# A change to a kernel

A Trainium2 kernel in raw Bass. Each change is traced through the code before it is run; then its result is given, and at the end why.

## The kernel

This version passes the check below. Parts that the changes do not touch are left out, as marked.

~~~python
from contextlib import ExitStack
import concourse.bass as bass
from concourse import mybir
ALU = mybir.AluOpType
ACT = mybir.ActivationFunctionType
AX = mybir.AxisListType
F32 = mybir.dt.float32
F32R = mybir.dt.float32r
BF16 = mybir.dt.bfloat16
U32 = mybir.dt.uint32
P = 128
EPS = 1e-5
TAKEN = 1e30
TOP = 2
def at_least(eng, sem, n):
    if n > 0:
        eng.wait_ge(sem, n)
def gated_block(nc, x, xT, ctxT, small, wqk, sguT, sdT, wguT, wdT, out):
    NB, L, N = x.shape
    C = ctxT.shape[1]
    D = wqk.shape[3]
    E = wguT.shape[0]
    I = sdT.shape[0]
    LT, NT, CT = L // P, N // P, C // P
    KI = [P, P, I - 2 * P]
    IT = len(KI)
    TT = NB * LT
    TOK = TT * P
    ROW = N // 2 + 2
    DST, WT = N // 2, N // 2 + 1
    GU = 2 * I + E
    REG = P + TOK
    NE = (TOK * TOP + (P - 1) * E) // P
    SLOTS = 4
    NQ = (NE + 2) // SLOTS + 1
    last_b = NB - 1
    HOT = 9
    ORDER = [IT - 1] + list(range(IT - 1))
    Z_BANK = [4, 5, 2, 3]
    DOWN_BANK = [6, 7, 0, 1]
    LAST_K = IT - 1
    xg = nc.dram_tensor("xg", (E * REG + P, ROW), U32, kind="Internal").ap()
    z = nc.dram_tensor("z", (TOP * TOK + NE * P, N), BF16, kind="Internal").ap()
    with ExitStack() as ctx:
        def sb(name, shape, dt=F32):
            return ctx.enter_context(nc.sbuf_tensor(name, shape, dt))
        def sem(name):
            return ctx.enter_context(nc.semaphore(name))
        bank = [ctx.enter_context(nc.psum_tensor(f"bank{i}", [P, 512], F32)) for i in range(8)]
# ... lines 50 to 52 left out
        bq_sb, bk_sb, g_sb = small_sb[:, 0:1], small_sb[:, 1:2], small_sb[:, 2:4]
# ... lines 54 to 74 left out
        nmx = sb("nmx", [P, LT])
        den = sb("den", [P, LT])
        rden = sb("rden", [P, LT])
# ... lines 78 to 89 left out
        before = sb("before", [P, E, LT])
# ... lines 91 to 110 left out
        KP = NT // 2
        wgu_lo = sb("wgu_lo", [P, KP, E, 2 * I], BF16)
        top = -(-nc.sbuf_base // 32) * 32
        def place(items, start):
            made = []
            for name, shape, dt in items:
                start = -(-start // 32) * 32
                made.append(nc.alloc_sbuf_tensor_at(name, shape, dt, offset=start))
                n = 1
                for d in shape[1:]:
                    n *= d
                start += n * (2 if dt == BF16 else 4)
            assert start <= nc.sbuf_usable_end, (start, nc.sbuf_usable_end)
            return made, start
# ... lines 125 to 134 left out
        (xT_raw, cx, wqk_sb, q_hi, q_lo, k_hi, k_lo, prob, xT_hi, xT_lo, probT_hi, probT_lo, lnr2), _end = place((
            ("xT_raw", [P, NT, L], F32), ("cx", [P, CT, L], F32), ("wqk_sb", [P, CT, 2, D], F32),
            ("q_hi", [P, L], F32R), ("q_lo", [P, L], F32R), ("k_hi", [P, L], F32R), ("k_lo", [P, L], F32R),
            ("prob", [P, LT, L], F32), ("xT_hi", [P, NT, L], F32R), ("xT_lo", [P, NT, L], F32R),
            ("probT_hi", [P, NT, L], F32R), ("probT_lo", [P, NT, L], F32R), ("lnr2", [P, LT, N], F32)), att)
# ... lines 140 to 160 left out
            ("digits", [P, NQ, 2 * SLOTS - 1], F32),
            ("big", [P, max(NE, TT), E], F32), ("big2", [P, NE, E], F32), ("limit", [P, NE], F32), ("over", [P, NE], F32)),
            held + SLOTS * ROW * 4)
        assert big_end <= _end
        xtb = xt[:].rearrange("p s r -> p (s r)").bitcast(BF16).rearrange("p (s r) -> p s r", s=SLOTS)
        lnb_rows = [v[:].rearrange("p j r -> p (j r)").bitcast(BF16).rearrange("p (j r) -> p j r", j=LT)[:, :, 0:N] for v in lnb]
        def wgu(k, e, lo, n):
            return wgu_lo[:, k, e, lo:lo + n] if k < KP else wgu_hi[:, k - KP, e, lo:lo + n]
        s = {n: sem(n) for n in (
            "ctx_in ctx1_in w_in small_in sgu_in sd_in wgu_in wgu2_in wd_in const gates split_hi split_lo "
            "stat1 var1 rstd1 stat2 var2 rstd2 coef ln2 proj qhi qlo t2 lnThi lnTlo xThi xTlo probT probTlo eng nmax expd rden prb tp "
            "xmm x1 base lgcopy lgT lgshift rexp pick order weight rank place placed scat rowsb rowsb2 sgate sup sigd hid hhi hlo dm shared "
            "sent packed xT_in padrows padout tabs cxt xev cgu csig ch ct cev cy yev dchain pchain hot zsum comb outd").split()}
        s_xl = [sem(f"xt_in{i}") for i in range(SLOTS)]
        s_yd = [sem(f"y_out{i}") for i in range(SLOTS)]
        s_za = [sem(f"za_in{b}") for b in range(NB)]
        s_zb = [sem(f"zb_in{i}") for i in range(TT // 2)]
        X_IN = [sem(f"x_in{b}") for b in range(NB)]
        def sup_at(b, c):
            return {(last_b, 0): IT * last_b, (last_b - 1, 2): IT * last_b + 1}.get((b, c), IT * b + c + 1)
        def gate_bank(b, c):
            if b == last_b:
                return bank[2 if c == 1 else 0]
            return bank[0 if c == 1 else 2]
        def up_bank(b, c):
            return bank[1 if c == 1 or (b == last_b - 1 and c == 2) else 3]
        def down_bank(b, j):
            return bank[DOWN_BANK[j] if b == last_b else 6 + j % 2]
        def lnT(b):
            return (probT_hi, probT_lo) if b == last_b else (lnT_hi, lnT_lo)
        def logit_bank(b):
            return bank[{last_b: 4, last_b - 1: 1}.get(b, 7)]
        def rank_bank(b):
            return bank[{last_b: 5, last_b - 1: 0}.get(b, 6)]
        QK_BANK = 0
        energy_bank = lambda b, j: bank[4 + j] if b == 0 else bank[j % 2]
        turn_bank = lambda first, j: bank[(2 if first else 4) + j % 2]
        hot = wgu_lo[:, 0, 0, 0:512]
        CONSTS = 18 + 2 * SLOTS - 1
        block = ctx.enter_context(nc.Block())
        @block.sync
        def _(sp):
            def load_x(b):
                sp.dma_start(acc[:, LT * b:LT * (b + 1), :], x[b].rearrange("(j p) n -> p j n", p=P)).then_inc(X_IN[b], 16)
            def load_ctx(b):
                dst, done = (cx1, "ctx1_in") if b == 1 else (cx, "ctx_in")
                sp.dma_start(dst[:], ctxT[b].rearrange("(k p) l -> p k l", p=P)).then_inc(s[done], 16)
            def load_xT(b):
                sp.dma_start(xT_raw[:], xT[b].rearrange("(k p) l -> p k l", p=P)).then_inc(s["xT_in"], 16)
            load_ctx(0)
            sp.dma_start(wqk_sb[:], wqk).then_inc(s["w_in"], 16)
            load_xT(0)
            load_ctx(1)
            load_x(0)
            sp.dma_start(sgu_raw[:], sguT.rearrange("(k p) i -> p k i", p=P)).then_inc(s["sgu_in"], 16)
            for k in range(IT):
                sp.dma_start(sd_raw[0:KI[k], k, :], sdT[k * P:k * P + KI[k], :]).then_inc(s["sd_in"], 16)
            sp.wait_ge(s["padrows"], 1)
            for e in range(E + 1):
                sp.dma_start(xg[e * REG:e * REG + P, :], padr[:]).then_inc(s["padout"], 16)
            for b in range(1, NB):
                if b > 1:
                    sp.wait_ge(s["proj"], 2 * b)
                    load_ctx(b)
                sp.wait_ge(s["xThi"], b)
                sp.wait_ge(s["xTlo"], b)
                load_xT(b)
                load_x(b)
            sp.wait_ge(s["padout"], 16 * (E + 1))
            sp.wait_ge(s["scat"], 16 * TOP * TT)
            sp.wait_ge(s["tabs"], 1)
            sp.wait_ge(s["t2"], TT)
            def load_tile(u, slot_, free):
                if free is not None:
                    sp.wait_ge(s["xev"], free)
                row = sp.value_load(erow[0:1, u:u + 1], min_val=0, max_val=E * REG)
                sp.dma_start(xt[:, slot_, :], xg[bass.ds(row, P), :]).then_inc(s_xl[slot_], 16)
# ... lines 238 to 246 left out
            def load_za(b):
                sp.dma_start(za[:, LT * b:LT * (b + 1)], zt[0, :, LT * b:LT * (b + 1)]).then_inc(s_za[b], 16)
# ... lines 249 to 265 left out
        def _(pool):
# ... lines 267 to 274 left out
            nc.gpsimd.tensor_copy(identb[:], ident[:]).then_inc(s["const"], 1)
            def iota(t, pattern, base, mult=0):
                nc.gpsimd.iota(t, pattern, base=base, channel_multiplier=mult,
                               allow_small_or_imprecise_dtypes=True).then_inc(s["const"], 1)
# ... lines 279 to 295 left out
            def link(ins):
                chain[0] += 1
                ins.then_inc(s["pchain"], 1)
                pool.wait_ge(s["pchain"], chain[0])
            def gate(c):
                return tg[:, c:c + 1].to_broadcast([P, LT])
            def factor1(b):
                pool.wait_ge(s["var1"], b + 1)
                link(nc.gpsimd.tensor_tensor(rs[0][:], ve[0][:], half[:], ALU.pow))
                nc.gpsimd.tensor_tensor(rs[0][:], rs[0][:], gate(0), ALU.mult).then_inc(s["rstd1"], 1)
            def factors2(b):
                pool.wait_ge(s["var2"], b + 1)
                nc.gpsimd.tensor_tensor(rs[1][:], ve[1][:], half[:], ALU.pow).then_inc(s["rstd2"], 1)
                pool.wait_ge(s["rstd2"], b + 1)
                if b:
                    pool.wait_ge(s["base"], LT * b)
                link(nc.gpsimd.tensor_tensor(grow[:], rs[1][:], gate(1), ALU.mult))
                link(nc.gpsimd.tensor_tensor(grow[:], grow[:], ones[:, 0:LT], ALU.add))
                link(nc.gpsimd.tensor_tensor(drop[:], rs[1][:], gate(2), ALU.mult))
                nc.gpsimd.tensor_tensor(drop[:], drop[:], mv[1][:, :, 0], ALU.mult).then_inc(s["coef"], 1)
            def x_low(b):
                pool.wait_ge(s["xThi"], b + 1)
                at_least(pool, s["xmm"], LT * b)
                nc.gpsimd.tensor_tensor(xT_lo[:], xT_raw[:], xT_hi[:].bitcast(F32), ALU.subtract).then_inc(s["xTlo"], 1)
            pool.wait_ge(s["xT_in"], 16)
            nc.gpsimd.tensor_copy(xT_hi[:], xT_raw[:]).then_inc(s["xThi"], 1)
# ... lines 322 to 325 left out
            nc.gpsimd.tensor_tensor(sgu_lo[:], sgu_raw[:], sgu_hi[:].bitcast(F32), ALU.subtract).then_inc(s["split_lo"], 1)
            for k in range(KP):
                pool.dma_start(wgu_lo[:, k], wguT[:, k * P:(k + 1) * P, :].rearrange("e p i -> p e i")).then_inc(s["wgu_in"], 16)
            def down_low():
                for k in range(IT):
                    pool.wait_ge(s["split_hi"], 2 + k)
                    nc.gpsimd.tensor_tensor(sd_lo[0:KI[k], k, :], sd_raw[0:KI[k], k, :], sd_hi[0:KI[k], k, :].bitcast(F32),
                                            ALU.subtract).then_inc(s["split_lo"], 1)
            def hidden_low(b, c):
                n = IT * b + c
                m = KI[ORDER[c]]
                pool.wait_ge(s["hhi"], n + 1)
                nc.gpsimd.tensor_tensor(hT_lo[0:m, ORDER[c], :], sig[0:m, n % 2, :], hT_hi[0:m, ORDER[c], :].bitcast(F32),
                                        ALU.subtract).then_inc(s["hlo"], 1)
            def scatter(b, c):
                pool.wait_ge(s["order"], TOP * (b + 1))
                pool.wait_ge(s["placed"], b + 1)
                pool.wait_ge(s["weight"], b + 1)
                link(nc.gpsimd.tensor_copy(lnb[c][:].bitcast(F32)[:, :, WT], cwg[:, c, :]))
                pool.wait_ge(s[("rowsb", "rowsb2")[c]], b + 1)
                for j in range(LT):
                    nc.gpsimd.indirect_dma_start(
                        out=xg, out_offset=bass.IndirectOffsetOnAxis(ap=slot[:, c, j:j + 1], axis=0),
                        in_=lnb[c][:, j, :], in_offset=None).then_inc(s["scat"], 16)
            def rows_copy(b):
                pool.wait_ge(s["ln2"], LT * (b + 1))
                if b:
                    pool.wait_ge(s["scat"], 16 * TOP * LT * b)
                nc.gpsimd.tensor_copy(lnb_rows[0], lnr2[:]).then_inc(s["rowsb"], 1)
# ... lines 355 to 374 left out
            rows_copy(b)
            pool.wait_ge(s["xTlo"], NB)
            pool.wait_ge(s["eng"], TT)
            pool.wait_ge(s["tp"], TT)
            for k in range(KP, NT):
                pool.dma_start(wgu_hi[:, k - KP], wguT[:, k * P:(k + 1) * P, :].rearrange("e p i -> p e i")).then_inc(s["wgu2_in"], 16)
            scatter(b, 0)
            factors2(last_b)
            scatter(b, 1)
            pool.wait_ge(s["xmm"], TT)
            for k in range(IT):
                pool.dma_start(wd_sb[0:KI[k], k], wdT[:, k * P:k * P + KI[k], :].rearrange("e p n -> p e n")).then_inc(s["wd_in"], 16)
            rows_copy(last_b)
            scatter(last_b, 0)
            scatter(last_b, 1)
            def send(u, r):
                pool.wait_ge(s["yev"], u + 1)
                nc.gpsimd.indirect_dma_start(
                    out=z, out_offset=bass.IndirectOffsetOnAxis(ap=dest[:, u:u + 1], axis=0),
                    in_=ysb[:, r, :], in_offset=None).then_inc(s_yd[r], 16)
# ... lines 395 to 397 left out
        def _(pe):
            def turn(src, dst):
                for k in range(NT):
                    mm = pe.transpose(dst[:, k * P:(k + 1) * P], src[:, k * P:(k + 1) * P], ident[:])
                return mm
            def three(dst, a_hi, a_lo, b_hi, b_lo, first, last_):
                pe.matmul(dst, a_lo, b_hi, start=first, stop=False)
                pe.matmul(dst, a_hi, b_lo, start=False, stop=False)
                return pe.matmul(dst, a_hi, b_hi, start=False, stop=last_)
            def project(b, n):
                if b == 1:
                    pe.wait_ge(s["ctx1_in"], 16)
                else:
                    pe.wait_ge(s["ctx_in"], 16 * max(b, 1))
                if b == 1:
                    pe.wait_ge(s["qlo"], n + 1)
                elif b:
                    pe.wait_ge(s["hid"], IT * (b - 2) + 2)
                for k in range(CT):
                    mm = pe.matmul(bank[QK_BANK + n][:, :], wqk_sb[:, k, n, :], (cx1 if b == 1 else cx)[:, k, :], start=(k == 0), stop=(k == CT - 1))
                mm.then_inc(s["proj"], 1)
            def energy(b, j):
                if b == 0 or j < 2:
                    pe.wait_ge(s["qlo"], 2 * (b + 1))
                else:
                    pe.wait_ge(s["expd"], LT * b + j - 1)
                tok = slice(j * P, (j + 1) * P)
                three(energy_bank(b, j)[:, :], q_hi[:, tok], q_lo[:, tok], k_hi[:], k_lo[:], True, True).then_inc(s["eng"], 1)
            def turn_prob(b, j):
                pe.wait_ge(s["prb"], LT * b + j + 1)
                if j >= 2:
                    pe.wait_ge(s["probTlo"], LT * b + j - 1)
                elif b:
                    pe.wait_ge(s["lnTlo"], LT * (b - 1) + j + 3)
                turn(prob[:, j], turn_bank(b == 0, j)).then_inc(s["tp"], 1)
            def mix(b, rows=range(LT)):
                pe.wait_ge(s["probTlo"], LT * (b + 1))
                pe.wait_ge(s["xTlo"], b + 1)
                for j in rows:
                    if j >= 2:
                        pe.wait_ge(s["x1"], LT * b + j - 1)
                    elif b == last_b:
                        pe.wait_ge(s["shared"], LT * (b - 2) + j + 3)
                    elif b:
                        pe.wait_ge(s["place"], b)
                    for k in range(NT):
                        mm = three(bank[6 + j % 2][:, :], xT_hi[:, k, j * P:(j + 1) * P], xT_lo[:, k, j * P:(j + 1) * P],
                                   probT_hi[:, k, :], probT_lo[:, k, :], k == 0, k == NT - 1)
                    mm.then_inc(s["xmm"], 1)
            def turn_ln2(b, j):
                pe.wait_ge(s["ln2"], LT * b + j + 1)
                if j >= 2:
                    pe.wait_ge(s["lnTlo"], LT * b + j - 1)
                else:
                    pe.wait_ge(s["probTlo"], LT * b + j + 3)
                turn(lnr2[:, j], turn_bank(False, j)).then_inc(s["t2"], 1)
            def turn_logits(b):
                pe.wait_ge(s["lgcopy"], b + 1)
                if b == last_b:
                    pe.wait_ge(s["lnTlo"], TT)
                elif b == last_b - 1:
                    pe.wait_ge(s["expd"], TT)
                elif b:
                    pe.wait_ge(s["shared"], LT * b)
                else:
                    pe.wait_ge(s["x1"], LT)
                for j in range(LT):
                    mm = pe.transpose(logit_bank(b)[:, j * E:(j + 1) * E], lgT[:, j * P:(j + 1) * P], ident[0:E, 0:E])
                mm.then_inc(s["lgT"], 1)
            def rank(b):
                pe.wait_ge(s["pick"], b + 1)
                sel = picked[:].rearrange("p j e -> p (j e)")
                pe.matmul(rank_bank(b)[:, 0:LT * E], tri[:], sel, start=True, stop=True)
                pe.matmul(rank_bank(b)[:, LT * E:2 * LT * E], ones[:], sel, start=True, stop=True).then_inc(s["rank"], 1)
            def wide_shared(b, c, half_, ks=range(NT)):
                row = ORDER[c]
                m = KI[row] + (E if half_ and row == IT - 1 else 0)
# ... lines 475 to 485 left out
                if ks[-1] == NT - 1:
                    mm.then_inc(s[("sgate", "sup")[half_]], 1)
            def wide_free(b, c, half_):
                n = IT * b + c
                if b == last_b and c == 2:
                    pe.wait_ge(*((s["sigd"], IT * b + 1) if half_ == 0 else (s["hid"], IT * b + 1)))
                elif b == last_b and c == 1:
                    pe.wait_ge(*((s["sigd"], IT * b) if half_ == 0 else (s["hid"], IT * b)))
                elif b == last_b:
                    pe.wait_ge(s["hid"], IT * (b - 1) + 2 - half_)
                elif b == last_b - 1 and c == 2:
                    pe.wait_ge(s["hid"], n if half_ else n - 1)
                elif b == last_b - 1 and c == 1:
                    pe.wait_ge(s["place"], b + 1)
                elif c == 0:
                    at_least(pe, s["hid"], IT * b)
                elif c == 1:
                    pe.wait_ge(s["expd"], LT * (b + 2))
                else:
                    pe.wait_ge(s["hid"], IT * b + 1)
            def down(b, j, parts=range(IT)):
                dst = down_bank(b, j)
                if b == 0 and j == 0:
                    pe.wait_ge(s["split_lo"], 1 + IT)
                if parts[0] == 0:
                    if b == last_b:
                        pe.wait_ge(*((s["yev"], NE) if j < 2 else (s["ch"], NE)))
                    elif j >= 2:
                        pe.wait_ge(s["shared"], LT * b + j - 1)
# ... lines 515 to 519 left out
                    k = ORDER[c]
                    m = KI[k]
                    mm = three(dst[:, :], hT_hi[0:m, k, tok], hT_lo[0:m, k, tok],
                               sd_hi[0:m, k, :], sd_lo[0:m, k, :], c == 0, c == IT - 1 and b < last_b)
                if parts[-1] == IT - 1 and b < last_b:
                    mm.then_inc(s["dm"], 1)
            pe.wait_ge(s["hot"], 1)
            for _ in range(HOT):
                pe.matmul(bank[7][:, :], hot[:, 0:P], hot, start=True, stop=True)
            pe.wait_ge(s["w_in"], 16)
            project(0, 0)
            project(0, 1)
            pe.wait_ge(s["qhi"], 2)
            pe.wait_ge(s["qlo"], 1)
            for j in range(2):
                tok = slice(j * P, (j + 1) * P)
                pe.matmul(energy_bank(0, j)[:, :], q_lo[:, tok], k_hi[:], start=True, stop=False)
                pe.matmul(energy_bank(0, j)[:, :], q_hi[:, tok], k_hi[:], start=False, stop=False)
            pe.wait_ge(s["qlo"], 2)
            for j in range(2):
                tok = slice(j * P, (j + 1) * P)
                pe.matmul(energy_bank(0, j)[:, :], q_hi[:, tok], k_lo[:], start=False, stop=True).then_inc(s["eng"], 1)
            energy(0, 2)
            energy(0, 3)
            project(1, 0)
            pe.wait_ge(s["const"], CONSTS)
            for j in range(LT):
                turn_prob(0, j)
            project(1, 1)
            for b in range(last_b - 1):
                mix(b)
                if b == 0:
                    energy(1, 0)
                    energy(1, 1)
                    energy(1, 2)
                    turn_ln2(0, 0)
                    turn_ln2(0, 1)
                    energy(1, 3)
# ... lines 558 to 635 left out
            def experts(q):
                w = pe.value_load(epack_i[0:1, q:q + 1], min_val=0, max_val=E ** (2 * SLOTS - 1) - 1)
                return [(w // E ** i) % E for i in range(2 * SLOTS - 1)]
            def rows_in(u, r, q):
                pe.wait_ge(s_xl[r], 16 * (q + 1))
                at_least(pe, s["xev"], u)
                for k in range(NT):
                    mm = pe.transpose(bankXT[:, k * P:(k + 1) * P], xtb[:, r, k * P:(k + 1) * P], identb[:])
                mm.then_inc(s["cxt"], 1)
            def wide(u, v, e):
                if u == 1:
                    pe.wait_ge(s["hid"], IT * NB)
                pe.wait_ge(s["xev"], u + 1)
                at_least(pe, s["ch"], u - 1)
                for half_ in range(2):
                    for k in range(NT):
                        mm = pe.matmul(bank[2 * v + half_][:, 0:I], xTb[:, v, k, :], wgu(k, bass.ds(e, 1), half_ * I, I),
                                       start=(k == 0), stop=(k == NT - 1))
                mm.then_inc(s["cgu"], 1)
            def turn_hidden(u, v):
                pe.wait_ge(s["ch"], u + 1)
                at_least(pe, s["cev"], u)
                for k in range(IT):
                    mm = pe.transpose(bankHT[:, k * P:(k + 1) * P], hrow[:, v, k * P:(k + 1) * P], identb[:])
                mm.then_inc(s["ct"], 1)
            def narrow(u, v, e):
                if u == 0:
                    pe.wait_ge(s["shared"], LT * last_b)
                pe.wait_ge(s["cev"], u + 1)
                at_least(pe, s["yev"], u - 1)
                for k in range(IT):
                    mm = pe.matmul(bank[6 + v][:, :], hTb[0:KI[k], v, k, :], wd_sb[0:KI[k], k, bass.ds(e, 1), :],
                                   start=(k == 0), stop=(k == IT - 1))
                mm.then_inc(s["cy"], 1)
            def step(q, r, ids):
                u = SLOTS * q + r
                if 2 <= u <= NE + 1:
                    turn_hidden(u - 2, r % 2)
                if u >= 3:
                    narrow(u - 3, (r - 3) % 2, ids[r])
                if u + 1 < NE:
                    rows_in(u + 1, (r + 1) % SLOTS, q + 1 if r == SLOTS - 1 else q)
                if u < NE:
                    wide(u, r % 2, ids[r + SLOTS - 1])
# ... lines 680 to 689 left out
            pe.wait_ge(s["wgu2_in"], 16 * (NT - KP))
            pe.wait_ge(s["wd_in"], 16 * IT)
            ids = experts(0)
            for u in range(NE + 3):
# ... lines 694 to 699 left out
            def routed(t):
                pe.wait_ge(s_za[t // LT], 16)
                pe.wait_ge(s_zb[t // 2], 16)
                at_least(pe, s["comb"], t - len(Z_BANK) + 1)
                dst = bank[Z_BANK[t % len(Z_BANK)]]
                pe.matmul(dst[:, :], identb[:], za[:, t, :], start=True, stop=False)
                pe.matmul(dst[:, :], identb[:], zb[:, t, :], start=False, stop=True).then_inc(s["zsum"], 1)
            def routed_last(j):
                t = LT * last_b + j
                dst = down_bank(last_b, j)
                pe.wait_ge(s_za[last_b], 16)
                pe.wait_ge(s_zb[t // 2], 16)
                pe.matmul(dst[:, :], identb[:], za[:, t, :], start=False, stop=False)
                pe.matmul(dst[:, :], identb[:], zb[:, t, :], start=False, stop=True).then_inc(s["dm"], 1)
            for j in (2, 3, 0, 1):
                down(last_b, j)
# ... lines 716 to 720 left out
        def _(act):
            def leave(dst, src, done):
                act.copy(dst, src[:, :].rearrange("p (k l) -> p k l", k=NT)).then_inc(s[done], 1)
            def qk(b):
                at_least(act, s["eng"], LT * b)
                for n, (dst, bias) in enumerate(((q_hi, bq_sb), (k_hi, bk_sb))):
                    act.wait_ge(s["proj"], 2 * b + n + 1)
                    act.activation(dst[:], bank[QK_BANK + n][:, :], ACT.Identity, bias=bias).then_inc(s["qhi"], 1)
            def x_high(b):
                act.wait_ge(s["xT_in"], 16 * (b + 1))
                at_least(act, s["xmm"], LT * b)
                act.copy(xT_hi[:], xT_raw[:]).then_inc(s["xThi"], 1)
            def soft(b, j):
                act.wait_ge(s["nmax"], LT * b + j + 1)
                at_least(act, s["tp"], LT * b)
                act.activation(prob[:, j, :], energy_bank(b, j)[:, :], ACT.Exp, bias=nmx[:, j:j + 1],
                               accum_out=den[:, j:j + 1]).then_inc(s["expd"], 1)
            def normalise(b, j):
                act.wait_ge(s["rden"], LT * b + j + 1)
                act.activation(prob[:, j, :], prob[:, j, :], ACT.Identity, bias=less_mean[:],
                               scale=rden[:, j:j + 1]).then_inc(s["prb"], 1)
            def rows_again(b):
                act.wait_ge(s["ln2"], LT * (b + 1))
                at_least(act, s["scat"], 16 * TOP * LT * b)
                act.copy(lnb_rows[1], lnr2[:]).then_inc(s["rowsb2"], 1)
            def prob_high(b, j):
                at_least(act, s["xmm"], LT * b)
                act.wait_ge(s["tp"], LT * b + j + 1)
                leave(probT_hi[:, :, j * P:(j + 1) * P], turn_bank(b == 0, j), "probT")
            def ln2_high(b, j):
                if b == 0:
                    act.wait_ge(s["split_lo"], 1)
                if b == last_b:
                    act.wait_ge(s["xmm"], TT)
                else:
                    at_least(act, s["sup"], IT * b)
                act.wait_ge(s["t2"], LT * b + j + 1)
                leave(lnT(b)[0][:, :, j * P:(j + 1) * P], turn_bank(False, j), "lnThi")
            def gate_shared(b, c):
                n = IT * b + c
                m = KI[ORDER[c]]
                act.wait_ge(s["sgate"], n + 1)
                at_least(act, s["hlo"], n - 1)
                act.activation(sig[0:m, n % 2, :], gate_bank(b, c)[0:m, :], ACT.Sigmoid).then_inc(s["sigd"], 1)
            def hidden_high(b, c):
                n = IT * b + c
                m = KI[ORDER[c]]
                act.wait_ge(s["hid"], n + 1)
                at_least(act, s["dm"], LT * b)
                if n == 0:
                    act.wait_ge(s["split_lo"], 1 + IT)
                act.copy(hT_hi[0:m, ORDER[c], :], sig[0:m, n % 2, :]).then_inc(s["hhi"], 1)
            def logits_out(b):
                m = KI[IT - 1]
                act.wait_ge(s["sup"], sup_at(b, 0))
                at_least(act, s["lgT"], b)
                act.copy(lgT[:], up_bank(b, 0)[m:m + E, :]).then_inc(s["lgcopy"], 1)
            def add_ln2(b, j):
                act.wait_ge(s["coef"], b + 1)
                act.wait_ge(s["ln2"], LT * (b + 1))
                t = LT * b + j
                act.activation(acc[:, t, :], acc[:, t, :], ACT.Identity, bias=drop[:, j:j + 1],
                               scale=grow[:, j:j + 1]).then_inc(s["base"], 1)
            act.dma_start(small_sb[:], small).then_inc(s["small_in"], 16)
            act.wait_ge(s["small_in"], 16)
            act.activation(tg[:, 0:2], g_sb, ACT.Tanh).then_inc(s["gates"], 1)
            act.activation(tg[:, 2:3], g_sb[:, 1:2], ACT.Tanh, scale=-1.0).then_inc(s["gates"], 1)
            act.wait_ge(s["const"], CONSTS)
            act.activation(warm[:], less_mean[:], ACT.Exp)
            qk(0)
            soft(0, 0)
            soft(0, 1)
            normalise(0, 0)
            soft(0, 2)
            normalise(0, 1)
            soft(0, 3)
            for j in range(LT):
                prob_high(0, j)
            qk(1)
            act.wait_ge(s["sgu_in"], 16)
            act.copy(sgu_hi[:], sgu_raw[:]).then_inc(s["split_hi"], 1)
            act.wait_ge(s["sd_in"], 16 * IT)
            for k in range(IT):
                act.copy(sd_hi[0:KI[k], k, :], sd_raw[0:KI[k], k, :]).then_inc(s["split_hi"], 1)
            def choice_exp(b):
                act.wait_ge(s["lgshift"], 2 * (b + 1))
                at_least(act, s["weight"], b)
                act.activation(rexp_sb[:], shifted[:], ACT.Exp).then_inc(s["rexp"], 1)
            for b in range(last_b - 1):
                x_high(b + 1)
# ... lines 811 to 885 left out
            def sigmoid(u, v):
                act.wait_ge(s["cgu"], u + 1)
                at_least(act, s["ch"], u - 1)
                act.activation(sigc[:, v, :], bank[2 * v][:, 0:I], ACT.Sigmoid).then_inc(s["csig"], 1)
            def hidden_out(u, v):
                act.wait_ge(s["ct"], u + 1)
                at_least(act, s["cy"], u - 1)
                act.copy(hTb[:, v], bankHT[:, 0:IT * P].rearrange("p (k l) -> p k l", k=IT)).then_inc(s["cev"], 1)
            def step(q, r):
                u = SLOTS * q + r
                if 1 <= u <= NE:
                    sigmoid(u - 1, (r - 1) % 2)
                if 2 <= u <= NE + 1:
                    hidden_out(u - 2, r % 2)
# ... lines 900 to 902 left out
        def _(dve):
            V = nc.vector
            chain = [0]
            def link(ins):
                chain[0] += 1
                ins.then_inc(s["dchain"], 1)
                dve.wait_ge(s["dchain"], chain[0])
            def statistics(rows, n, b, j):
                link(V.bn_stats(out=st[n][:, j, :], in_=rows))
                V.bn_aggr(out=mv[n][:, j, :], in_=st[n][:, j, :]).then_inc(s[f"stat{n + 1}"], 1)
            def variance(n, b):
                dve.wait_ge(s[f"stat{n + 1}"], LT * (b + 1))
                V.tensor_scalar(ve[n][:], mv[n][:, :, 1], EPS, None, ALU.add).then_inc(s[f"var{n + 1}"], 1)
            def ln1_stats(b, j):
                dve.wait_ge(X_IN[b], 16)
                statistics(acc[:, LT * b + j, :], 0, b, j)
            def qk_low(b):
                for n, (dst, hi, bias) in enumerate(((q_lo, q_hi, bq_sb), (k_lo, k_hi, bk_sb))):
                    dve.wait_ge(s["qhi"], 2 * b + n + 1)
                    V.scalar_tensor_tensor(out=dst[:], in0=bank[QK_BANK + n][:, :], scalar=bias, in1=hi[:].bitcast(F32),
                                           op0=ALU.add, op1=ALU.subtract).then_inc(s["qlo"], 1)
            def row_max(b, j):
                dve.wait_ge(s["eng"], LT * b + j + 1)
                V.tensor_reduce(nmx[:, j:j + 1], energy_bank(b, j)[:, :], AX.X, ALU.max, negate=True).then_inc(s["nmax"], 1)
            def over_sum(b, j):
                dve.wait_ge(s["expd"], LT * b + j + 1)
                at_least(dve, s["prb"], LT * b)
                V.reciprocal(rden[:, j:j + 1], den[:, j:j + 1]).then_inc(s["rden"], 1)
            def centred(j):
                dve.wait_ge(s["rden"], j + 1)
                dve.wait_ge(s["prb"], j)
                V.tensor_scalar(prob[:, j, :], prob[:, j, :], rden[:, j:j + 1], -1.0 / N, ALU.mult, ALU.add).then_inc(s["prb"], 1)
            def residual(b, rows=range(LT)):
                dve.wait_ge(s["rstd1"], b + 1)
                early = 0 < b < last_b
                if early and rows[0] == 0:
                    ln1_stats(b + 1, 0)
                for j in rows:
                    t = LT * b + j
                    dve.wait_ge(s["xmm"], t + 1)
                    V.scalar_tensor_tensor(out=acc[:, t, :], in0=bank[6 + j % 2][:, :], scalar=rs[0][:, j:j + 1],
                                           in1=acc[:, t, :], op0=ALU.mult, op1=ALU.add).then_inc(s["x1"], 1)
                    dve.wait_ge(s["x1"], t + 1)
                    statistics(acc[:, t, :], 1, b, j)
                    if early and j + 1 < LT:
                        ln1_stats(b + 1, j + 1)
            def ln2_apply(b):
# ... lines 950 to 952 left out
                if b == 0:
                    row_max(1, 0)
                    row_max(1, 1)
                dve.wait_ge(s["rstd2"], b + 1)
                at_least(dve, s["t2"], LT * b)
                at_least(dve, s["rowsb"], b)
                at_least(dve, s["rowsb2"], b)
                for j in range(LT):
                    t = LT * b + j
                    V.tensor_scalar(lnr2[:, j, :], acc[:, t, :], mv[1][:, j, 0:1], rs[1][:, j:j + 1],
                                    ALU.subtract, ALU.mult).then_inc(s["ln2"], 1)
            def low(dst, hi, src, b, done_hi, done_lo, j):
                tok = slice(j * P, (j + 1) * P)
                dve.wait_ge(s[done_hi], LT * b + j + 1)
                V.tensor_tensor(dst[:, :, tok], src[:, :].rearrange("p (k l) -> p k l", k=NT),
                                hi[:, :, tok].bitcast(F32), ALU.subtract).then_inc(s[done_lo], 1)
            def prob_low(b, j):
                at_least(dve, s["xmm"], LT * b)
                low(probT_lo, probT_hi, turn_bank(b == 0, j), b, "probT", "probTlo", j)
            def ln2_low(b, j):
                if b < last_b:
                    at_least(dve, s["sup"], IT * b)
                if b == 0:
                    dve.wait_ge(s["split_lo"], 1)
                low(lnT(b)[1], lnT(b)[0], turn_bank(False, j), b, "lnThi", "lnTlo", j)
            def over_e(v):
                return v.rearrange("p (j a) -> p j a", a=1).to_broadcast([P, v.shape[1], E])
# ... lines 980 to 1002 left out
            def weights(b):
                dve.wait_ge(s["rexp"], b + 1)
                link(V.tensor_reduce(rv[0][:], rexp_sb[:, :, 0:E], AX.X, ALU.add))
                link(V.reciprocal(cwg[:, 0, :], rv[0][:]))
                V.tensor_tensor(cwg[:, 1, :], cwg[:, 0, :], rexp_sb[:, :, E], ALU.mult).then_inc(s["weight"], 1)
# ... lines 1008 to 1028 left out
            def tables_tiles():
                link(V.tensor_tensor(cnt[:], filled[:, 0:E], region0[:], ALU.subtract))
                link(V.tensor_tensor(ahead[:], filled[:, 1:E + 1], filled[:, 0:E], ALU.subtract))
                parts = big[:].rearrange("p t e -> p (t e)")[:, 0:E * TT].rearrange("p (e j) -> p e j", e=E)
                link(V.tensor_tensor(parts, cnt[:].rearrange("p (e a) -> p e a", a=1).to_broadcast([P, E, TT]),
                                     fill_at[:].rearrange("p (a j) -> p a j", a=1).to_broadcast([P, E, TT]), ALU.is_gt))
                link(V.tensor_reduce(ntile[:], parts, AX.X, ALU.add))
                link(V.tensor_tensor_scan(tend[:], ones[:, 0:E], ntile[:], 0.0, ALU.mult, ALU.add))
                link(V.tensor_scalar(skip[:], ntile[:], -float(P), float(REG), ALU.mult, ALU.add))
                link(V.tensor_tensor(start, over_e(tile_no[:, 0:NE]), across(tend), ALU.is_ge))
            def tables_limits():
                link(V.tensor_tensor(big2[:], start, across(ahead), ALU.mult))
                link(V.tensor_reduce(limit[:], big2[:], AX.X, ALU.add))
                link(V.tensor_scalar(limit[:], limit[:], filled[:, 0:1], -float(P), ALU.add, ALU.add))
            def tables_rows():
                link(V.tensor_tensor(big2[:], start, across(skip), ALU.mult))
                link(V.tensor_reduce(tf[:], big2[:], AX.X, ALU.add))
                link(V.tensor_tensor(tf[:], tf[:], tile_row[:], ALU.add))
                V.tensor_tensor(erow[:], tf[:], limit[:], ALU.min).then_inc(s["tabs"], 1)
            def tables_again():
                link(V.tensor_tensor(over[:], tf[:], limit[:], ALU.subtract))
                link(V.scalar_tensor_tensor(out=again[:], in0=over[:], scalar=part[:], in1=unused_at[:],
                                            op0=ALU.is_gt, op1=ALU.mult))
            def tables_experts():
                link(V.tensor_reduce(tf[:], start, AX.X, ALU.add))
                link(V.tensor_scalar(etab[:, SLOTS:SLOTS + NE], tf[:], float(E - 1), None, ALU.min))
                steps = etab[:].rearrange("p (q r) -> p q r", r=SLOTS)
                mine = powers[:].rearrange("p (a i) -> p a i", a=1)
                V.tensor_tensor(digits[:, :, 0:SLOTS - 1], steps[:, 0:NQ, 1:SLOTS],
                                mine[:, :, 0:SLOTS - 1].to_broadcast([P, NQ, SLOTS - 1]), ALU.mult)
                link(V.tensor_tensor(digits[:, :, SLOTS - 1:], steps[:, 1:NQ + 1, :],
                                     mine[:, :, SLOTS - 1:].to_broadcast([P, NQ, SLOTS]), ALU.mult))
                link(V.tensor_reduce(epack[:], digits[:], AX.X, ALU.add))
                V.tensor_copy(epack_i[:], epack[:]).then_inc(s["packed"], 1)
            def tables_sent():
                link(V.tensor_scalar(slot_rows[:], tile_no[:].rearrange("p (q r) -> p r q", r=SLOTS), tend[:, E - 2:E - 1], None, ALU.is_lt))
                link(V.tensor_reduce(slot_sum[:], slot_rows[:], AX.X, ALU.add))
                V.tensor_scalar(sent_i[:], slot_sum[:], 1.0, 16.0, ALU.max, ALU.mult).then_inc(s["sent"], 1)
            def shared_hidden(b, c):
                n = IT * b + c
                m = KI[ORDER[c]]
                dve.wait_ge(s["sigd"], n + 1)
                dve.wait_ge(s["sup"], sup_at(b, c))
                V.tensor_tensor(sig[0:m, n % 2, :], sig[0:m, n % 2, :], up_bank(b, c)[0:m, :], ALU.mult).then_inc(s["hid"], 1)
            def hidden_low(b, c):
                n = IT * b + c
                k = ORDER[c]
                m = KI[k]
                dve.wait_ge(s["hhi"], n + 1)
                V.tensor_tensor(hT_lo[0:m, k, :], sig[0:m, n % 2, :], hT_hi[0:m, k, :].bitcast(F32),
                                ALU.subtract).then_inc(s["hlo"], 1)
            def shared_out(b, j):
                t = LT * b + j
                dve.wait_ge(s["dm"], t + 1)
                dve.wait_ge(s["base"], t + 1)
                V.scalar_tensor_tensor(out=acc[:, t, :], in0=down_bank(b, j)[:, :], scalar=tg[:, 1:2],
                                       in1=acc[:, t, :], op0=ALU.mult, op1=ALU.add).then_inc(s["shared"], 1)
            V.memset(hot, 0.0).then_inc(s["hot"], 1)
            dve.wait_ge(s["small_in"], 16)
            qk_low(0)
            row_max(0, 0)
            row_max(0, 1)
            over_sum(0, 0)
            row_max(0, 2)
            over_sum(0, 1)
            row_max(0, 3)
            over_sum(0, 2)
            centred(2)
            over_sum(0, 3)
            centred(3)
            for j in range(LT):
                prob_low(0, j)
            dve.wait_ge(s["const"], CONSTS)
            dve.wait_ge(s["gates"], 2)
            for j in range(LT):
                ln1_stats(0, j)
            variance(0, 0)
            for b in range(last_b - 1):
                if b == 0:
# ... lines 1108 to 1211 left out
            def rows_out(u, r):
                dve.wait_ge(s["cxt"], u + 1)
                at_least(dve, s["cgu"], u - 1)
                V.tensor_tensor(dest[:, u:u + 1], xt[:, r, DST:DST + 1], again[:, u:u + 1], ALU.max)
                V.tensor_copy(wt[:, u:u + 1], xt[:, r, WT:WT + 1])
                V.tensor_copy(xTb[:, r % 2], bankXT[:, 0:N].rearrange("p (k l) -> p k l", k=NT)).then_inc(s["xev"], 1)
            def hidden(u, v):
                dve.wait_ge(s["csig"], u + 1)
                at_least(dve, s["ct"], u - 1)
                V.tensor_tensor(hrow[:, v, 0:I], sigc[:, v, :], bank[2 * v + 1][:, 0:I], ALU.mult).then_inc(s["ch"], 1)
            def result(u, v, slot_, q):
                dve.wait_ge(s["cy"], u + 1)
                at_least(dve, s_yd[slot_], 16 * q)
                V.tensor_scalar(ysb[:, slot_, :], bank[6 + v][:, :], wt[:, u:u + 1].bitcast(F32), None,
                                ALU.mult).then_inc(s["yev"], 1)
            def step(q, r):
                u = SLOTS * q + r
                if 1 <= u <= NE:
                    hidden(u - 1, (r - 1) % 2)
                if 3 <= u:
                    result(u - 3, (r - 3) % 2, (r - 3) % SLOTS, q if r == 3 else q - 1)
                if u + 1 < NE:
                    rows_out(u + 1, (r + 1) % SLOTS)
# ... lines 1235 to 1240 left out
            def add_routed(t):
                dve.wait_ge(s["zsum"], t + 1)
                dve.wait_ge(s["base"], t + 1)
                V.scalar_tensor_tensor(out=acc[:, t, :], in0=bank[Z_BANK[t % len(Z_BANK)]][:, :], scalar=tg[:, 1:2],
                                       in1=acc[:, t, :], op0=ALU.mult, op1=ALU.add).then_inc(s["comb"], 1)
# ... lines 1246 to 1249 left out
def kernel(x, ctx_1024, g_xattn, g_ffn, L0_xattn_Wq, L0_xattn_bq, L0_xattn_Wk, L0_xattn_bk, L0_ffn_router_w,
# ... lines 1251 to 1255 left out
    T = lambda a: np.asarray(a).swapaxes(-1, -2)
# ... lines 1257 to 1267 left out
    args = [nc.dram_tensor(n, a.shape, mb.dt.from_np(a.dtype), kind="ExternalInput").ap() for n, a in arrays.items()]
    shape = np.asarray(x).shape
    o = nc.dram_tensor("out", (shape[0] * shape[1], shape[2]), mb.dt.float32, kind="ExternalOutput").ap()
# ... lines 1271 to 1274 left out
~~~

## The check

Each version is built for the chip and then run in the instruction-level simulator with its race detector on. The run must end, and the outputs must be finite and agree with the reference within bounds. A version can fail by a data race, a semaphore race, a deadlock, NaN or inf, wrong values, a read of memory that it has not written, or a refusal by the build. The simulator fills memory that was never written with NaN and refuses most reads of bytes that still belong to an earlier tile. The race detector takes semaphore waits and drains, with what follows from them, as order. Queue order serves between TensorE's matmuls and transposes, except in the row-tile case below; on another engine it does not order a compute instruction's write after an earlier compute instruction's read, whatever the distance. It also counts as data races, when nothing orders them, two engines on one PSUM bank and 32-partition quadrant, reads included; two matmuls from different row tiles of one tiling mode into one bank and quadrant; and two Pool instructions in which different Q7 cores both read or both write the same 16 partitions, the cores being counted from each operand's start partition. A wait on an engine's compute instruction covers its earlier compute instructions. Most reads of SBUF or PSUM bytes last written under another tensor's name are refused, padding included.

## Change 1, to the kernel above

~~~diff
--- before.py
+++ after.py
@@ -34,7 +34,7 @@
     SLOTS = 4
     NQ = (NE + 2) // SLOTS + 1
     last_b = NB - 1
-    HOT = 9
+    HOT = 7
     ORDER = [IT - 1] + list(range(IT - 1))
     Z_BANK = [4, 5, 2, 3]
     DOWN_BANK = [6, 7, 0, 1]
@@ -167,8 +167,8 @@
         def wgu(k, e, lo, n):
             return wgu_lo[:, k, e, lo:lo + n] if k < KP else wgu_hi[:, k - KP, e, lo:lo + n]
         s = {n: sem(n) for n in (
-            "ctx_in ctx1_in w_in small_in sgu_in sd_in wgu_in wgu2_in wd_in const gates split_hi split_lo "
-            "stat1 var1 rstd1 stat2 var2 rstd2 coef ln2 proj qhi qlo t2 lnThi lnTlo xThi xTlo probT probTlo eng nmax expd rden prb tp "
+            "ctx_in ctx0a_in ctx0b_in ctx1_in w_in small_in sgu_in sd_in wgu_in wgu2_in wd_in const gates split_hi split_lo "
+            "stat1 var1 rstd1 stat2 var2 rstd2 coef ln2 proj qhi qlo qhalf t2 lnThi lnTlo xThi xTlo probT probTlo eng nmax expd rden prb tp "
             "xmm x1 base lgcopy lgT lgshift rexp pick order weight rank place placed scat rowsb rowsb2 sgate sup sigd hid hhi hlo dm shared "
             "sent packed xT_in padrows padout tabs cxt xev cgu csig ch ct cev cy yev dchain pchain hot zsum comb outd").split()}
         s_xl = [sem(f"xt_in{i}") for i in range(SLOTS)]
@@ -194,7 +194,7 @@
             return bank[{last_b: 5, last_b - 1: 0}.get(b, 6)]
         QK_BANK = 0
         energy_bank = lambda b, j: bank[4 + j] if b == 0 else bank[j % 2]
-        turn_bank = lambda first, j: bank[(2 if first else 4) + j % 2]
+        turn_bank = lambda first, j: bank[2 + j if first else 4 + j % 2]
         hot = wgu_lo[:, 0, 0, 0:512]
         CONSTS = 18 + 2 * SLOTS - 1
         block = ctx.enter_context(nc.Block())
@@ -207,8 +207,9 @@
                 sp.dma_start(dst[:], ctxT[b].rearrange("(k p) l -> p k l", p=P)).then_inc(s[done], 16)
             def load_xT(b):
                 sp.dma_start(xT_raw[:], xT[b].rearrange("(k p) l -> p k l", p=P)).then_inc(s["xT_in"], 16)
-            load_ctx(0)
             sp.dma_start(wqk_sb[:], wqk).then_inc(s["w_in"], 16)
+            for k, done in enumerate(("ctx0a_in", "ctx0b_in")):
+                sp.dma_start(cx[:, k, :], ctxT[0, k * P:(k + 1) * P, :]).then_inc(s[done], 16)
             load_xT(0)
             load_ctx(1)
             load_x(0)
@@ -404,18 +405,26 @@
                 pe.matmul(dst, a_lo, b_hi, start=first, stop=False)
                 pe.matmul(dst, a_hi, b_lo, start=False, stop=False)
                 return pe.matmul(dst, a_hi, b_hi, start=False, stop=last_)
-            def project(b, n):
-                if b == 1:
-                    pe.wait_ge(s["ctx1_in"], 16)
-                else:
-                    pe.wait_ge(s["ctx_in"], 16 * max(b, 1))
-                if b == 1:
-                    pe.wait_ge(s["qlo"], n + 1)
-                elif b:
-                    pe.wait_ge(s["hid"], IT * (b - 2) + 2)
-                for k in range(CT):
+            def project(b, n, ks=range(CT)):
+                if ks[0] == 0:
+                    if b == 1:
+                        pe.wait_ge(s["ctx1_in"], 16)
+                        pe.wait_ge(s["qlo"], 2)
+                    else:
+                        pe.wait_ge(s["ctx_in"], 16 * (b - 1))
+                        pe.wait_ge(s["hid"], IT * (b - 2) + 2)
+                for k in ks:
                     mm = pe.matmul(bank[QK_BANK + n][:, :], wqk_sb[:, k, n, :], (cx1 if b == 1 else cx)[:, k, :], start=(k == 0), stop=(k == CT - 1))
-                mm.then_inc(s["proj"], 1)
+                if ks[-1] == CT - 1:
+                    mm.then_inc(s["proj"], 1)
+            def project_first():
+                pe.wait_ge(s["w_in"], 16)
+                for k, done in enumerate(("ctx0a_in", "ctx0b_in")):
+                    pe.wait_ge(s[done], 16)
+                    for n in (1, 0):
+                        mm = pe.matmul(bank[QK_BANK + n][:, :], wqk_sb[:, k, n, :], cx[:, k, :], start=(k == 0), stop=(k == CT - 1))
+                        if k == CT - 1:
+                            mm.then_inc(s["proj"], 1)
             def energy(b, j):
                 if b == 0 or j < 2:
                     pe.wait_ge(s["qlo"], 2 * (b + 1))
@@ -425,7 +434,7 @@
                 three(energy_bank(b, j)[:, :], q_hi[:, tok], q_lo[:, tok], k_hi[:], k_lo[:], True, True).then_inc(s["eng"], 1)
             def turn_prob(b, j):
                 pe.wait_ge(s["prb"], LT * b + j + 1)
-                if j >= 2:
+                if b and j >= 2:
                     pe.wait_ge(s["probTlo"], LT * b + j - 1)
                 elif b:
                     pe.wait_ge(s["lnTlo"], LT * (b - 1) + j + 3)
@@ -526,26 +535,31 @@
             pe.wait_ge(s["hot"], 1)
             for _ in range(HOT):
                 pe.matmul(bank[7][:, :], hot[:, 0:P], hot, start=True, stop=True)
-            pe.wait_ge(s["w_in"], 16)
-            project(0, 0)
-            project(0, 1)
-            pe.wait_ge(s["qhi"], 2)
-            pe.wait_ge(s["qlo"], 1)
+            project_first()
+            pe.wait_ge(s["qhalf"], 1)
             for j in range(2):
                 tok = slice(j * P, (j + 1) * P)
-                pe.matmul(energy_bank(0, j)[:, :], q_lo[:, tok], k_hi[:], start=True, stop=False)
-                pe.matmul(energy_bank(0, j)[:, :], q_hi[:, tok], k_hi[:], start=False, stop=False)
-            pe.wait_ge(s["qlo"], 2)
+                if j == 0:
+                    pe.matmul(energy_bank(0, j)[:, :], q_hi[:, tok], k_hi[:], start=True, stop=False)
+                    pe.wait_ge(s["qlo"], 1)
+                    pe.matmul(energy_bank(0, j)[:, :], q_hi[:, tok], k_lo[:], start=False, stop=False)
+                else:
+                    pe.matmul(energy_bank(0, j)[:, :], q_hi[:, tok], k_hi[:], start=True, stop=False)
+                    pe.matmul(energy_bank(0, j)[:, :], q_hi[:, tok], k_lo[:], start=False, stop=False)
+            pe.wait_ge(s["qhalf"], 2)
             for j in range(2):
                 tok = slice(j * P, (j + 1) * P)
-                pe.matmul(energy_bank(0, j)[:, :], q_hi[:, tok], k_lo[:], start=False, stop=True).then_inc(s["eng"], 1)
+                pe.matmul(energy_bank(0, j)[:, :], q_lo[:, tok], k_hi[:], start=False, stop=True).then_inc(s["eng"], 1)
             energy(0, 2)
             energy(0, 3)
             project(1, 0)
             pe.wait_ge(s["const"], CONSTS)
-            for j in range(LT):
-                turn_prob(0, j)
-            project(1, 1)
+            turn_prob(0, 0)
+            turn_prob(0, 1)
+            project(1, 1, (0,))
+            turn_prob(0, 2)
+            turn_prob(0, 3)
+            project(1, 1, (1,))
             for b in range(last_b - 1):
                 mix(b)
                 if b == 0:
@@ -733,7 +747,8 @@
             def soft(b, j):
                 act.wait_ge(s["nmax"], LT * b + j + 1)
                 at_least(act, s["tp"], LT * b)
-                act.activation(prob[:, j, :], energy_bank(b, j)[:, :], ACT.Exp, bias=nmx[:, j:j + 1],
+                dst = energy_bank(0, j)[:, :] if b == 0 and j else prob[:, j, :]
+                act.activation(dst, energy_bank(b, j)[:, :], ACT.Exp, bias=nmx[:, j:j + 1],
                                accum_out=den[:, j:j + 1]).then_inc(s["expd"], 1)
             def normalise(b, j):
                 act.wait_ge(s["rden"], LT * b + j + 1)
@@ -787,12 +802,15 @@
             act.activation(tg[:, 2:3], g_sb[:, 1:2], ACT.Tanh, scale=-1.0).then_inc(s["gates"], 1)
             act.wait_ge(s["const"], CONSTS)
             act.activation(warm[:], less_mean[:], ACT.Exp)
-            qk(0)
+            act.wait_ge(s["proj"], 1)
+            act.activation(k_hi[:], bank[QK_BANK + 1][:, :], ACT.Identity, bias=bk_sb).then_inc(s["qhi"], 1)
+            act.wait_ge(s["proj"], 2)
+            act.activation(q_hi[:, 0:L // 2], bank[QK_BANK][:, 0:L // 2], ACT.Identity, bias=bq_sb).then_inc(s["qhalf"], 1)
+            act.activation(q_hi[:, L // 2:], bank[QK_BANK][:, L // 2:], ACT.Identity, bias=bq_sb).then_inc(s["qhi"], 1)
             soft(0, 0)
             soft(0, 1)
             normalise(0, 0)
             soft(0, 2)
-            normalise(0, 1)
             soft(0, 3)
             for j in range(LT):
                 prob_high(0, j)
@@ -931,7 +949,7 @@
             def centred(j):
                 dve.wait_ge(s["rden"], j + 1)
                 dve.wait_ge(s["prb"], j)
-                V.tensor_scalar(prob[:, j, :], prob[:, j, :], rden[:, j:j + 1], -1.0 / N, ALU.mult, ALU.add).then_inc(s["prb"], 1)
+                V.tensor_scalar(prob[:, j, :], energy_bank(0, j)[:, :], rden[:, j:j + 1], -1.0 / N, ALU.mult, ALU.add).then_inc(s["prb"], 1)
             def residual(b, rows=range(LT)):
                 dve.wait_ge(s["rstd1"], b + 1)
                 early = 0 < b < last_b
@@ -1085,17 +1103,24 @@
                                        in1=acc[:, t, :], op0=ALU.mult, op1=ALU.add).then_inc(s["shared"], 1)
             V.memset(hot, 0.0).then_inc(s["hot"], 1)
             dve.wait_ge(s["small_in"], 16)
-            qk_low(0)
+            def first_low(dst, src, hi, bias, done):
+                V.scalar_tensor_tensor(out=dst, in0=src, scalar=bias, in1=hi.bitcast(F32),
+                                       op0=ALU.add, op1=ALU.subtract).then_inc(s[done], 1)
+            q_bank, k_bank = bank[QK_BANK], bank[QK_BANK + 1]
+            dve.wait_ge(s["qhi"], 1)
+            first_low(k_lo[:], k_bank[:, :], k_hi[:], bk_sb, "qlo")
+            dve.wait_ge(s["qhalf"], 1)
+            first_low(q_lo[:, 0:L // 2], q_bank[:, 0:L // 2], q_hi[:, 0:L // 2], bq_sb, "qhalf")
+            dve.wait_ge(s["qhi"], 2)
+            first_low(q_lo[:, L // 2:], q_bank[:, L // 2:], q_hi[:, L // 2:], bq_sb, "qlo")
             row_max(0, 0)
             row_max(0, 1)
+            row_max(0, 2)
             over_sum(0, 0)
-            row_max(0, 2)
-            over_sum(0, 1)
             row_max(0, 3)
-            over_sum(0, 2)
-            centred(2)
-            over_sum(0, 3)
-            centred(3)
+            for j in range(1, LT):
+                over_sum(0, j)
+                centred(j)
             for j in range(LT):
                 prob_low(0, j)
             dve.wait_ge(s["const"], CONSTS)
~~~

### Trace

1. The diff in order.
 - `HOT` 9 to 7: dummy matmuls into bank 7.
 - New semaphores `ctx0a_in`, `ctx0b_in`, `qhalf`.
 - `turn_bank(True, j)`: banks 2,3,2,3 become 2,3,4,5.
 - SP: `wqk_sb` first, then `cx[:, 0]` and `cx[:, 1]` as two DMAs on separate semaphores.
 - PE: `project` takes `ks`; `project_first` fills banks 0 and 1, k-slice by k-slice, with n = 1 before 0.
 - `turn_prob`: no `probTlo` wait for b = 0.
 - PE start: new order of the energy products in banks 4 and 5, waits on `qhalf`; `project(1, 1)` split around two turns.
 - ACT `soft`: for b = 0, j > 0 the exponentials go in place to banks 5, 6, 7.
 - ACT: `qk(0)` becomes k_hi, q_hi left half, q_hi right half; `normalise(0, 1)` goes.
 - DVE: `centred` reads `energy_bank(0, j)`; `qk_low(0)` becomes three `first_low` calls; a new order of row_max, over_sum and centred.

2. `HOT` and the input DMAs. Seven matmuls with `start=True` write bank 7 and nobody reads them; `energy(0, 3)` restarts that bank on the same engine. `project_first` waits `w_in` 16, then `ctx0a_in` 16 before `cx[:, 0]` and `ctx0b_in` 16 before `cx[:, 1]`. Each semaphore has one DMA, so 16 means landed.

3. `project` counts. `ctx_in` is now incremented only by `load_ctx(b)` for b >= 2, so b = 2 needs 16 and b = 3 needs 32; `16 * (b - 1)` gives these. For b = 1 both n wait `qlo` 2, and `qlo` is raised once by k_lo and once by q_lo's right half: 2 in all, as before, so later counts such as `qlo >= 4` stand. The enumerations `(0,)` and `(1,)` cover k = 0 and 1. The two DMAs and the enumerate likewise fit CT = 2; the input shape is set in left-out lines of `kernel`.

4. `project_first` in detail. The order is bank 1 start, bank 0 start, bank 1 stop (`proj` 1), bank 0 stop (`proj` 2). The groups are in different banks, so neither start clears the other's bits. ACT reads bank 1 after `proj` 1 and bank 0 after `proj` 2. `qhi` gets k_hi then q_hi right: 2 in all, in line with `2 * b + n + 1` for b = 1.

5. Is `qhalf` met by different increments? ACT raises it after q_hi left; DVE raises it after q_lo left, but only past its own `dve.wait_ge(s["qhalf"], 1)`. So value 1 is always ACT's and value 2 always DVE's. PE's wait for 1 covers ACT's earlier k_hi; its wait for 2 covers q_lo[:, 0:256]. With j = 0, 1 only columns 0 to 255 are read. `qlo` 1 covers k_lo. `energy(0, 2)` waits `qlo` 2, which follows DVE's wait on `qhi` 2, so q_hi right is complete. No semaphore race here.

6. Which engines use banks 0 and 1 between `proj` 2 and `project(1, 0)`? ACT's lines are:
 `act.activation(k_hi[:], bank[QK_BANK + 1][:, :]...)` then inc `qhi`;
 `act.activation(q_hi[:, 0:L // 2], bank[QK_BANK][:, 0:L // 2]...)` then inc `qhalf`;
 `act.activation(q_hi[:, L // 2:], bank[QK_BANK][:, L // 2:]...)` then inc `qhi`.
 DVE's are: wait `qhi` 1, read bank 1; wait `qhalf` 1, read `q_bank[:, 0:L // 2]`; wait `qhi` 2, read `q_bank[:, L // 2:]`.
 Bank 1 is ordered: ACT has finished with it at `qhi` 1.
 For bank 0, take the left-half DVE read. It starts once `qhalf` is 1 and k_lo is done. At that value ACT has finished only its left-half read. ACT's right-half read is its next instruction, with no wait in between. DVE does not wait for `qhi` 2 until after the left-half read. ACT waits for nothing from DVE before the right-half read. So the two reads are unordered in both directions.

7. Do different columns rescue it? L = 512 fp32 fills one 2 KiB bank, so columns 0 to 255 and 256 to 511 are the same bank, and both operands cover 128 partitions, hence every quadrant. The Trainium skill's page "PSUM — Partial Sum Buffer" states that two engines on one bank and quadrant collide, ScalarE read with VectorE read included, whether the columns are the same or disjoint. The check counts this too. The previous `qk` and `qk_low` differed: DVE read bank 0 at `qhi` 1 while ACT read bank 1, and `qhi` 2 guarded bank 1. The split into halves brings both engines into bank 0.

8. Could another wait order them indirectly? PE sits between through `qhalf` and `qlo`; ACT's next wait after q_hi right is `nmax` 1, which is later than the pair. DVE's k_lo read delays the left-half read in time, but gives no edge. The conflict follows on the printed lines.

9. The in-place exponentials. `soft(0, 1)` waits `nmax` 2, so DVE's maximum of bank 5 is complete. It writes fp32 to PSUM, which ScalarE may do. `centred(1)` follows `over_sum(0, 1)`, which waits `expd` 2. j = 2 and 3 use banks 6 and 7 in the same way. `row_max(0, 2)` and `row_max(0, 3)` read banks 6 and 7 before ACT touches them. `centred(j)` waits `prb` j, so 1 is ACT's normalise and 2, 3, 4 are DVE's.

10. The turns. `turn_prob(0, 2)` writes bank 4 after `prb` 3; ACT's `soft(0, 0)` read of it precedes `prb` 1. `turn_prob(0, 3)` writes bank 5 after `prb` 4; `centred(1)` was `prb` 2. Banks 2 to 5 are all different, so the dropped `probTlo` wait is not missed. `turn_ln2(0, 0)` and `(0, 1)` wait `probTlo` 3 and 4 before reusing banks 4 and 5. `mix(0)` waits `probTlo` 4 before banks 6 and 7.

11. Weighing. The new places in steps 2 to 5, 9 and 10 close. Steps 6 and 7 leave one fault at the very start of the kernel: ACT's read of the right half of bank 0 against DVE's read of its left half, with no wait either way. It needs no later event and no values are harmed beforehand in the printed code. The forecast is a data race report through a PSUM bank conflict.

Verdict before the run: it fails with a data race (chance of passing: 4 in 100).

### Result

The version failed with a data race.

~~~text
PsumBankConflict: PSUM bank conflict (core 0): DVE READ(bank0) and the earlier Activation READ(bank0) both use PSUM bank 0, partitions 0-31, and nothing orders them: the earlier instruction is Activation instruction #7 and engine DVE is only synchronized with Activation instructions through #6.
Prior Instruction I-5745 : ACT Activation out=[dt.float32r@q_hi_62_set+256:[[512, 128], [1, 256]]] in=[dt.float32@bank0_set+256:[[512, 128], [1, 256]], dt.float32@small_sb_set:[[4, 128], [1, 1]], 1, 0] func=ActivationFunctionType.Identity  update:S[qhi]++1
Current Instruction I-6328 : DVE TensorScalarPtr wait:S[qhalf]>=1 out=[dt.float32r@q_lo_63_set:[[512, 128], [1, 256]]] in=[dt.float32@bank0_set:[[512, 128], [1, 256]], dt.float32@small_sb_set:[[4, 128], [1, 1]], dt.float32@q_hi_62_set:[[512, 128], [1, 256]]] op0=AluOpType.add reverse0=False op1=AluOpType.subtract reverse1=False apply_transpose=False is_tensor_scalar_addr=False is_scalar_tensor_tensor=True is_tensor_tensor_scan=False negate_second_output=False  update:S[qhalf]++1
~~~

## Trying a fix

Step 6 found this: I-5745 is ACT's right-half bank 0 read, instruction #7; I-6328 is DVE's left-half read, released by `qhalf` 1, synchronized only through #6. Raising the existing `qhi` 2 wait above that read supplies the order; ACT's split and PE's early start stay.

~~~diff
--- before.py
+++ after.py
@@ -1111,6 +1111,6 @@
             first_low(k_lo[:], k_bank[:, :], k_hi[:], bk_sb, "qlo")
             dve.wait_ge(s["qhalf"], 1)
+            dve.wait_ge(s["qhi"], 2)
             first_low(q_lo[:, 0:L // 2], q_bank[:, 0:L // 2], q_hi[:, 0:L // 2], bq_sb, "qhalf")
-            dve.wait_ge(s["qhi"], 2)
             first_low(q_lo[:, L // 2:], q_bank[:, L // 2:], q_hi[:, L // 2:], bq_sb, "qlo")
             row_max(0, 0)
~~~

With `qhi` 2 awaited first, both of ACT's bank 0 reads end before either DVE read of that bank. Every count is unchanged, and ACT reaches `qhi` 2 without needing DVE, so no cycle arises. DVE's `qhalf` increment still follows ACT's. The remaining risk is a second fault hidden by this early stop, most likely around the in-place exponentials, the turns or left-out lines; the printed waits there appear to close, so a pass is likely. Chance of passing: 87 in 100.

The patched version passed the check.

The pass confirms that ordering both DVE reads after both of ACT's cures the fault. The patch gives up the overlap in bank 0 and leaves the `qhalf` wait redundant there. "ACT reaches `qhi` 2 without needing DVE" is false: PE's `pe.wait_ge(s["hot"], 1)` precedes `project_first()`. DVE raises `hot` before the moved wait, so no cycle arises. The patched version was not run on a chip.

## Why change 1 failed

The rule that decides is from the Trainium skill's page "PSUM — Partial Sum Buffer": the guard goes by bank and quadrant, for reads too. Before the change each wait on `qhi` covered ACT's one read of a whole bank, so DVE came after ACT in both banks. On a chip, reads that do overlap raise `PSUM_COLLISION`, status 1004, and return wrong data; whether they overlap in this kernel was not run.

The trace in hindsight. The forecast was right. Step 6 decided it, and step 7 closed the escape through disjoint columns; both hold. Step 6's "ACT waits for nothing from DVE before the right-half read" is true of ACT's own waits alone: `proj` rests on DVE's `hot`, which is raised before both reads and orders neither after the other.

Step 3 took CT = 2, and the new `cx` slices with it, from inputs set in left-out lines of `kernel`. The patched version keeps the two-slice loads, the `qhalf` counts, the in-place exponentials and the four turn banks, so the doubts closed in steps 2, 3, 5, 9 and 10 raise no objection from the simulator.

To carry over. When a second engine may start on a PSUM bank before the first engine has finished with it, check each pair of their accesses to one bank and 32-partition quadrant: each pair needs an order, in either direction, reads and disjoint columns included.
